# Raw-Bass fused graph-attention, residual and layernorm kernel: five hand-synchronised engine streams, split-float32r scores, a four-step pipelined loop

A Trainium2 kernel in raw Bass, reviewed for correctness before it was run.

## The reference

~~~python
import numpy as np
import jax
import jax.numpy as jnp
def _softmax(x, axis=-1):
    return jax.nn.softmax(x, axis=axis)
def _gelu(x):
    return jax.nn.gelu(x, approximate=True)
def _silu(x):
    return jax.nn.silu(x)
def _sigmoid(x):
    return jax.nn.sigmoid(x)
def _layernorm(x, axis=-1, eps=1e-05):
    m = jnp.mean(x, axis=axis, keepdims=True)
    v = jnp.var(x, axis=axis, keepdims=True)
    return (x - m) / jnp.sqrt(v + eps)
def _scatter_add(tgt, idx, src, axis=0):
    return tgt.at[idx].add(src)
def _segment_sum(src, seg, n):
    return jax.ops.segment_sum(src, seg, n)
kernel_name = 'mk_adj_resnorm_d1_adj_r2_4fe635'
def setup_inputs(seed: int=0):
    np.random.seed(seed)
    _w = jnp.asarray
    def _rec_inputs():
        import jax
        import jax.numpy as jnp
        _gk = jax.random.key(seed)
        x = 7.22e-05 + 1 * jax.random.normal(jax.random.fold_in(_gk, 1), (32, 256, 256), jnp.float32)
        _a = jax.random.bernoulli(jax.random.fold_in(_gk, 2), 0.0625, (32, 256, 256))
        _a = jnp.logical_or(_a, jnp.swapaxes(_a, -1, -2))
        _a = jnp.logical_or(_a, jnp.eye(256, dtype=bool))
        _af = _a.astype(jnp.float32)
        _af = _af * jax.random.uniform(jax.random.fold_in(_gk, 3), (32, 256, 256), jnp.float32, 0.05, 1)
        adj = _af
        return (x, adj)
    x, adj = _rec_inputs()
    def _L0_gnn_setup():
        import jax, jax.numpy as jnp
        import numpy as np
        EMBED_DIM = 256
        NUM_HEADS = 8
        HEAD_DIM = EMBED_DIM // NUM_HEADS
        SCALE = HEAD_DIM ** (-0.5)
        B, S = (16, 512)
        key = jax.random.key(seed)
        ks = jax.random.split(key, 12)
        init = lambda k, shape: jax.random.normal(k, shape, dtype=jnp.float32) * EMBED_DIM ** (-0.5)
        return {'x': jax.random.normal(ks[0], (B, S, EMBED_DIM), dtype=jnp.float32), 'adj_matrix': jax.random.uniform(ks[1], (B, S, S), dtype=jnp.float32), 'bond_matrix': jax.random.uniform(ks[2], (B, S, S), dtype=jnp.float32), 'Wq': init(ks[3], (EMBED_DIM, EMBED_DIM)), 'bq': jnp.zeros((EMBED_DIM,), jnp.float32), 'Wk': init(ks[4], (EMBED_DIM, EMBED_DIM)), 'bk': jnp.zeros((EMBED_DIM,), jnp.float32), 'Wv': init(ks[5], (EMBED_DIM, EMBED_DIM)), 'bv': jnp.zeros((EMBED_DIM,), jnp.float32), 'Wo': init(ks[6], (EMBED_DIM, EMBED_DIM)), 'bo': jnp.zeros((EMBED_DIM,), jnp.float32), 'seq_len': S}
    _L0_gnn_all = _L0_gnn_setup()
    _L0_gnn_in = {k: v for k, v in _L0_gnn_all.items() if k in ('Wq', 'bq', 'Wk', 'bk', 'Wv', 'bv', 'Wo', 'bo')}
    del _L0_gnn_all
    return {'x': x, 'adj': adj, 'L0_gnn_Wq': _L0_gnn_in['Wq'], 'L0_gnn_bq': _L0_gnn_in['bq'], 'L0_gnn_Wk': _L0_gnn_in['Wk'], 'L0_gnn_bk': _L0_gnn_in['bk'], 'L0_gnn_Wv': _L0_gnn_in['Wv'], 'L0_gnn_bv': _L0_gnn_in['bv'], 'L0_gnn_Wo': _L0_gnn_in['Wo'], 'L0_gnn_bo': _L0_gnn_in['bo']}
def reference(x, adj, L0_gnn_Wq, L0_gnn_bq, L0_gnn_Wk, L0_gnn_bk, L0_gnn_Wv, L0_gnn_bv, L0_gnn_Wo, L0_gnn_bo):
    import jax
    import jax.numpy as jnp
    def _L0_gnn_ref(x, adj_matrix, bond_matrix, Wq, bq, Wk, bk, Wv, bv, Wo, bo, seq_len):
        import jax, jax.numpy as jnp
        import numpy as np
        EMBED_DIM = 256
        NUM_HEADS = 8
        HEAD_DIM = EMBED_DIM // NUM_HEADS
        SCALE = HEAD_DIM ** (-0.5)
        B, S = (16, 512)
        b = x.shape[0]
        def proj(W, bias):
            y = jnp.einsum('bse,fe->bsf', x, W) + bias
            return y.reshape(b, seq_len, NUM_HEADS, HEAD_DIM).transpose(0, 2, 1, 3)
        q, k, v = (proj(Wq, bq), proj(Wk, bk), proj(Wv, bv))
        scores = jnp.einsum('bhqd,bhkd->bhqk', q, k) * SCALE
        mask = (adj_matrix + bond_matrix)[:, None, :, :]
        scores = scores * mask
        attn = jax.nn.softmax(scores, axis=-1)
        ctx = jnp.einsum('bhqk,bhkd->bhqd', attn, v)
        ctx = ctx.transpose(0, 2, 1, 3).reshape(b, seq_len, EMBED_DIM)
        return jnp.einsum('bse,fe->bsf', ctx, Wo) + bo
    x = _layernorm(x + _L0_gnn_ref(x, adj, adj, L0_gnn_Wq, L0_gnn_bq, L0_gnn_Wk, L0_gnn_bk, L0_gnn_Wv, L0_gnn_bv, L0_gnn_Wo, L0_gnn_bo, 256), axis=-1)
    return x
_drawn_inputs = setup_inputs
def setup_inputs(seed=0):
    import zlib
    import numpy as np
    out = dict(_drawn_inputs(seed))
    spreads = {'L0_gnn_bq': (0.0, 0.457),
     'L0_gnn_bk': (0.0, 0.57),
     'L0_gnn_bv': (0.0, 0.1),
     'L0_gnn_bo': (0.0, 0.1)}
    factors = {}
    for name, (base, spread) in spreads.items():
        noise = np.random.default_rng([zlib.crc32(name.encode()), seed]).standard_normal(out[name].shape)
        drawn = base * np.exp(spread * noise) if base else spread * noise
        out[name] = jnp.asarray(drawn.astype(out[name].dtype))
    for name, factor in factors.items():
        out[name] = (out[name] * factor).astype(out[name].dtype)
    return out
~~~

## The kernel

A first version; none has passed the check yet.

The kernel computes eight-head attention with multiplicative adjacency masking, the output projection, the residual and the layernorm for 32 graphs, software-pipelined over graphs. Keys and queries are cut into float32r high and low parts and stacked on 128 partitions, so one matmul forms all four partial products. Scores are formed twice, by row for the maximum and by column for the probabilities, and the maximum is subtracted on the PE by accumulating into the masked PSUM bank. Hand-placed counting semaphores order the five engines and the SP and ACT DMA streams.

~~~python
from contextlib import ExitStack
import concourse.bass as bass
from concourse import mybir
from concourse.alu_op_type import AluOpType as ALU
ACT = mybir.ActivationFunctionType
F32 = mybir.dt.float32
F32R = mybir.dt.float32r
BF16 = mybir.dt.bfloat16
P = 128
B, S, E = 32, 256, 256
H, D = 8, 32
T = S // P
J = P // D
PAIRS = B // 2
LOW = 64
ROWS = LOW + H
EPS = 1e-5
LOWEST = -3.4028234e38
BODY = 4
FIRST = 3
LOOPS = 6
KQ_SLOTS = {1: 0, 2: 1, 4: 2, 5: 3}
V_SLOTS = {1: 0, 5: 1}
COLUMN_BANKS = 3
BANK_AGE = {0: 2, 1: 2, 2: 5}
def build(nc, x, x_t, adj, adj_t, wq, wk, wv, wo, bq, bk, bv, bo, out):
    ctx = ExitStack()
    with ctx:
        def sb(name, shape, dt=F32):
            return ctx.enter_context(nc.sbuf_tensor(name, shape, dt))
        def bank(name):
            return ctx.enter_context(nc.psum_tensor(name, [P, 512], F32))
        def sem(name):
            return ctx.enter_context(nc.semaphore(name))
        xt = sb("xt", [P, 2, T, 2, S])
        xr = sb("xr", [P, 2, 2, T, E])
        adj_rows = sb("adj_rows", [P, 2, 2, T, S])
        adj_cols = sb("adj_cols", [P, 2, 2, T, S])
        w_q, w_k, w_v, w_o = (sb(f"w_{n}", [P, T, E]) for n in "qkvo")
        b_q, b_k, b_v = (sb(f"b_{n}", [P, T]) for n in "qkv")
        b_o = sb("b_o", [1, E])
        bias = sb("bias", [P, E])
        whole = sb("whole", [P, 2, 512])
        parts = sb("parts", [P, 2, 4, T * 512], F32R)
        stack = sb("stack", [P, 2, 2, J, T * 512], F32R)
        v = sb("v", [P, 2, 2, T, E])
        top = sb("top", [P, 2, T, H])
        cut_top = sb("cut_top", [P, 2, T, ROWS], F32R)
        shift = sb("shift", [ROWS, S], F32R)
        pick = sb("pick", [ROWS, H, P], F32R)
        unused = sb("unused", [P, 2, S], BF16)
        probs = sb("probs", [P, H, T * S])
        folded = sb("folded", [P, H, S])
        inverse = sb("inverse", [P, S])
        context = sb("context", [P, 2, S])
        y = sb("y", [P, T, E])
        stats = sb("stats", [P, T, 6])
        mean_var = sb("mean_var", [P, T, 2])
        scale = sb("scale", [P, 4, T])
        result = sb("result", [P, 2, T, E])
        ident = sb("ident", [P, P])
        ones = sb("ones", [P, P])
        draft = probs[0:ROWS, 0:2, :].rearrange("p a (b k) -> p (a b) k", k=P)
        row_bank = [bank(f"row_bank{n}") for n in range(2)]
        col_bank = [bank(f"col_bank{n}") for n in range(COLUMN_BANKS)]
        ctx_bank = bank("ctx_bank")
        proj_bank = bank("proj_bank")
        out_bank = bank("out_bank")
        weights_in = sem("weights_in")
        xt_in, x_in, adj_in, adj_t_in = sem("xt_in"), sem("x_in"), sem("adj_in"), sem("adj_t_in")
        stacked = [sem(f"stacked{j}") for j in range(J)]
        stored = sem("stored")
        cleared, drafted, constants = sem("cleared"), sem("drafted"), sem("constants")
        picked = sem("picked")
        bias_made, bias_ready = sem("bias_made"), sem("bias_ready")
        kq_made, kq_high, kq_low = sem("kq_made"), sem("kq_high"), sem("kq_low")
        v_made, v_ready = sem("v_made"), sem("v_ready")
        rows_made, rows_used = sem("rows_made"), sem("rows_used")
        top_high, top_cut, top_turned, shift_ready = (
            sem("top_high"), sem("top_cut"), sem("top_turned"), sem("shift_ready"))
        cols_made, masked, shifted, probs_ready = (
            sem("cols_made"), sem("masked"), sem("shifted"), sem("probs_ready"))
        folded_ready = sem("folded_ready")
        ctx_made, inverted, ctx_ready = sem("ctx_made"), sem("inverted"), sem("ctx_ready")
        out_made, y_ready, stats_ready, mean_ready = (
            sem("out_made"), sem("y_ready"), sem("stats_ready"), sem("mean_ready"))
        var_added, sd_inverted, scale_ready = sem("var_added"), sem("sd_inverted"), sem("scale_ready")
        x_ready, result_ready = sem("x_ready"), sem("result_ready")
        def flat(tile):
            return tile.rearrange("p a b c -> p (a b c)")
        out_d = out.rearrange("b (t p) e -> b p t e", p=P)
        def wait(eng, what, value):
            if not isinstance(value, int) or value > 0:
                eng.wait_ge(what, value)
        def head(pair, which, o, b):
            j, t = o // T, o % T
            return stack[:, pair % 2, which, j, t * 512 + b * S:t * 512 + (b + 1) * S]
        def stand_apart(eng):
            eng.wait_ge(cleared, 1)
        turn = []
        def run_steps(eng, step):
            for g in range(-3, FIRST):
                step(g, g)
            with eng.Fori(0, LOOPS) as u:
                turn.append(u)
                for k in range(FIRST, FIRST + BODY):
                    step(u * BODY + k, k)
            for g in range(FIRST + LOOPS * BODY, B + 2):
                step(g, g)
        def todo(g, k):
            loop = not isinstance(g, int)
            return {
                "rows": loop or 0 <= g + 1 < B,
                "cols": loop or 0 <= g < B,
                "before": loop or 0 <= g - 1 < B,
                "second": loop or 0 <= g - 2 < B,
                "kq": k % 2 == 1 and (loop or (g + 3) // 2 < PAIRS),
                "v": k % 2 == 0 and (loop or (g + 2) // 2 < PAIRS),
            }
        def half(g, k, add):
            return (g + add) // 2 if isinstance(g, int) else turn[-1] * (BODY // 2) + (k + add) // 2
        block = ctx.enter_context(nc.Block())
        @block.sync
        def _(sp):
            for tile, dram in ((w_k, wk), (w_q, wq), (w_v, wv), (w_o, wo)):
                sp.dma_start(tile[:], dram).then_inc(weights_in, 16)
            for tile, dram in ((b_q, bq), (b_k, bk), (b_v, bv), (b_o, bo)):
                sp.dma_start(tile[:], dram).then_inc(weights_in, 16)
            sp.dma_start(flat(xt[:, 0]), x_t[0]).then_inc(xt_in, 16)
            def step(g, k):
                if not todo(g, k)["kq"]:
                    return
                pair, kp = half(g, k, 3), (k + 3) // 2
                if not isinstance(g, int) or g + 5 < 2 * PAIRS:
                    wait(sp, v_made, 2 * pair)
                    sp.dma_start(flat(xt[:, (kp + 1) % 2]), x_t[pair + 1]).then_inc(xt_in, 16)
                for which in range(2):
                    wait(sp, kq_low, 4 * pair + 2 * which + 2)
                    for j in range(J):
                        wait(sp, cols_made, 8 * g + 2 * j + 2)
                        for group in range(J):
                            part = group % 2 if which == 0 else group // 2
                            sp.dma_start(stack[D * group:D * (group + 1), kp % 2, which, j, :].bitcast(F32),
                                         parts[D * j:D * (j + 1), kp % 2, 2 * which + part, :].bitcast(F32)
                                         ).then_inc(stacked[j], 16)
            run_steps(sp, step)
        @block.tensor
        def _(pe):
            def rows(n, kn, o):
                if o % T == 0:
                    pe.wait_ge(stacked[o // T], half(n, kn, -(kn % 2)) * (8 * 16) + 8 * 16)
                wait(pe, rows_used, 8 * n + o - 1)
                q, key = head(kn // 2, 1, o, kn % 2), head(kn // 2, 0, o, kn % 2)
                for t in range(T):
                    last = nc.tensor.matmul(row_bank[o % 2][:, t * S:(t + 1) * S], q[:, t * P:(t + 1) * P], key,
                                            start=(t == 0), stop=True, skip_group_check=True)
                last.then_inc(rows_made, 1)
            def cols(g, k, o):
                wait(pe, probs_ready, 8 * g + o - BANK_AGE.get(o, COLUMN_BANKS) + 1)
                q, key = head(k // 2, 1, o, k % 2), head(k // 2, 0, o, k % 2)
                for t in range(T):
                    last = nc.tensor.matmul(col_bank[o % COLUMN_BANKS][:, t * S:(t + 1) * S],
                                            key[:, t * P:(t + 1) * P], q,
                                            start=(t == 0), stop=True, skip_group_check=True)
                last.then_inc(cols_made, 1)
            def subtract_top(g, o):
                if o == 0:
                    pe.wait_ge(shift_ready, g + 1)
                pe.wait_ge(masked, 8 * g + o + 1)
                nc.tensor.matmul(col_bank[o % COLUMN_BANKS][:], pick[:, o, :],
                                 shift[:].unsqueeze(1).to_broadcast([ROWS, T, S]),
                                 start=False, stop=True, skip_group_check=True).then_inc(shifted, 1)
            def turn_top(g, k):
                pe.wait_ge(top_cut, g + 1)
                wait(pe, y_ready, g - 1)
                for t in range(T):
                    last = nc.tensor.transpose(out_bank[0:ROWS, t * P:(t + 1) * P],
                                               cut_top[:, k % 2, t, :].bitcast(F32), ident[:])
                last.then_inc(top_turned, 1)
            def project_kq(pair, kp, c):
                w = w_k if c < 2 else w_q
                if c == 0:
                    pe.wait_ge(xt_in, 16 * pair + 16)
                    wait(pe, v_ready, 2 * pair)
                else:
                    pe.wait_ge(kq_high, 4 * pair + c)
                for t in range(T):
                    last = nc.tensor.matmul(proj_bank[:], w[:, t, (c % 2) * P:(c % 2 + 1) * P],
                                            xt[:, kp % 2, t].rearrange("p b s -> p (b s)"),
                                            start=(t == 0), stop=(t == T - 1))
                last.then_inc(kq_made, 1)
            def project_v(pair, kp, b):
                if b == 0:
                    pe.wait_ge(kq_high, 4 * pair + 4)
                else:
                    pe.wait_ge(v_ready, 2 * pair + 1)
                for n in range(T):
                    for t in range(T):
                        last = nc.tensor.matmul(proj_bank[:, n * E:(n + 1) * E],
                                                xt[:, kp % 2, t, b, n * P:(n + 1) * P], w_v[:, t, :],
                                                start=(n == 0 and t == 0), stop=(t == T - 1),
                                                skip_group_check=True)
                last.then_inc(v_made, 1)
            def weigh_v(g, k, half_):
                if half_ == 0:
                    pe.wait_ge(v_ready, g + 1)
                wait(pe, ctx_ready, 2 * g + half_)
                pe.wait_ge(folded_ready, 4 * g + 2 * half_ + 2)
                heads = range(J * half_, J * half_ + J)
                for t in range(T):
                    for o in heads:
                        c = D * (o % J)
                        nc.tensor.matmul(ctx_bank[c:c + D, 0:S], v[:, (k // 2) % 2, k % 2, t, o * D:(o + 1) * D],
                                         probs[:, o, t * S:(t + 1) * S], start=(t == 0), stop=(t == T - 1),
                                         tile_position=(0, c))
                for o in heads:
                    c = D * (o % J)
                    last = nc.tensor.matmul(ctx_bank[c:c + D, S:2 * S], ones[:, 0:D], folded[:, o, :],
                                            start=True, stop=True, tile_position=(0, c))
                last.then_inc(ctx_made, 1)
            def project_out(g):
                pe.wait_ge(ctx_ready, 2 * g + 2)
                if isinstance(g, int) and g + 1 == B:
                    pe.wait_ge(y_ready, g)
                else:
                    pe.wait_ge(shift_ready, g + 2)
                for n in range(T):
                    for f in range(T):
                        last = nc.tensor.matmul(out_bank[:, n * E:(n + 1) * E], context[:, f, n * P:(n + 1) * P],
                                                w_o[:, f, :], start=(n == 0 and f == 0), stop=(f == T - 1),
                                                skip_group_check=True)
                last.then_inc(out_made, 1)
            pe.wait_ge(constants, 1)
            pe.wait_ge(weights_in, 8 * 16)
            nc.tensor.matmul(out_bank[:, 0:E], ones[0:1, :], b_o[:], start=True, stop=False)
            for f in range(T):
                last = nc.tensor.matmul(out_bank[:, 0:E], b_v[:, f:f + 1].to_broadcast([P, P]), w_o[:, f, :],
                                        start=False, stop=(f == T - 1))
            last.then_inc(bias_made, 1)
            pe.wait_ge(bias_ready, 1)
            pe.wait_ge(picked, 1)
            def step(g, k):
                do = todo(g, k)
                for o in range(H):
                    if do["rows"]:
                        rows(g + 1, k + 1, o)
                    if do["cols"]:
                        cols(g, k, o)
                    if o == 0:
                        if do["before"]:
                            subtract_top(g - 1, H - 1)
                        if do["cols"]:
                            turn_top(g, k)
                    elif do["cols"]:
                        subtract_top(g, o - 1)
                    if do["kq"] and o in KQ_SLOTS:
                        project_kq(half(g, k, 3), (k + 3) // 2, KQ_SLOTS[o])
                    if do["v"] and o in V_SLOTS:
                        project_v(half(g, k, 2), (k + 2) // 2, V_SLOTS[o])
                    if o == 3 and do["before"]:
                        weigh_v(g - 1, k - 1, 1)
                    if o == 6 and do["before"]:
                        project_out(g - 1)
                    if o == 7 and do["cols"]:
                        weigh_v(g, k, 0)
            run_steps(pe, step)
        @block.vector
        def _(dve):
            def reduce_rows(n, kn, o):
                if o == 0:
                    dve.wait_ge(adj_in, half(n, kn, -(kn % 2)) * 16 + 16)
                dve.wait_ge(rows_made, 8 * n + o + 1)
                stand_apart(dve)
                for t in range(T):
                    last = nc.vector.tensor_tensor_reduce(
                        unused[:, t, :], row_bank[o % 2][:, t * S:(t + 1) * S],
                        adj_rows[:, (kn // 2) % 2, kn % 2, t, :], 1.0, LOWEST, ALU.mult, ALU.max,
                        top[:, kn % 2, t, o:o + 1])
                last.then_inc(rows_used, 1)
            def cut_tops(n, kn):
                dve.wait_ge(rows_used, 8 * n + 8)
                high, low = cut_top[:, kn % 2, :, 0:H], cut_top[:, kn % 2, :, LOW:ROWS]
                nc.vector.tensor_scalar(high, top[:, kn % 2], -1.0, None, ALU.mult).then_inc(top_high, 1)
                dve.wait_ge(top_high, n + 1)
                nc.vector.scalar_tensor_tensor(low, top[:, kn % 2], -1.0, high.bitcast(F32),
                                               ALU.mult, ALU.subtract).then_inc(top_cut, 1)
            def mask_cols(g, k, o):
                if o == 0:
                    dve.wait_ge(adj_t_in, half(g, k, -(k % 2)) * 16 + 16)
                dve.wait_ge(cols_made, 8 * g + o + 1)
                tile = col_bank[o % COLUMN_BANKS][:]
                nc.vector.tensor_tensor(tile, tile, adj_cols[:, (k // 2) % 2, k % 2].rearrange("p t s -> p (t s)"),
                                        ALU.mult).then_inc(masked, 1)
            def invert(g, half_):
                dve.wait_ge(ctx_made, 2 * g + half_ + 1)
                nc.vector.reciprocal(inverse[:], ctx_bank[:, S:2 * S]).then_inc(inverted, 1)
            def scale_context(g, half_):
                dve.wait_ge(inverted, 2 * g + half_ + 1)
                wait(dve, out_made, g)
                nc.vector.tensor_tensor(context[:, half_, :], ctx_bank[:, 0:S], inverse[:],
                                        ALU.mult).then_inc(ctx_ready, 1)
            def add_residual(g, k):
                dve.wait_ge(out_made, g + 1)
                dve.wait_ge(x_ready, g + 1)
                wait(dve, result_ready, g)
                nc.vector.tensor_tensor(y[:].rearrange("p t e -> p (t e)"), out_bank[:],
                                        xr[:, (k // 2) % 2, k % 2].rearrange("p t e -> p (t e)"),
                                        ALU.add).then_inc(y_ready, 1)
            def row_stats(g):
                dve.wait_ge(y_ready, g + 1)
                for t in range(T):
                    last = nc.vector.bn_stats(stats[:, t, :], y[:, t, :])
                last.then_inc(stats_ready, 1)
            def aggregate(g):
                dve.wait_ge(stats_ready, g + 1)
                wait(dve, scale_ready, g)
                stand_apart(dve)
                for t in range(T):
                    last = nc.vector.bn_aggr(mean_var[:, t, :], stats[:, t, :])
                last.then_inc(mean_ready, 1)
            nc.vector.memset(cut_top[:].bitcast(F32), 0.0)
            nc.vector.memset(scale[:, 1, :], -0.5)
            nc.vector.memset(ones[:], 1.0).then_inc(cleared, 1)
            dve.wait_ge(cleared, 1)
            dve.wait_ge(drafted, 3)
            nc.vector.tensor_copy(pick[:], draft).then_inc(picked, 1)
            dve.wait_ge(bias_made, 1)
            nc.vector.tensor_copy(bias[:], out_bank[:, 0:E]).then_inc(bias_ready, 1)
            def step(g, k):
                do = todo(g, k)
                for o in range(H):
                    if do["rows"]:
                        reduce_rows(g + 1, k + 1, o)
                        if o == H - 1:
                            cut_tops(g + 1, k + 1)
                    if do["cols"]:
                        mask_cols(g, k, o)
                    if do["before"]:
                        if o == 0:
                            invert(g - 1, 0)
                        if o == 1:
                            scale_context(g - 1, 0)
                        if o == 4:
                            invert(g - 1, 1)
                        if o == 5:
                            scale_context(g - 1, 1)
                        if o == 7:
                            add_residual(g - 1, k - 1)
                    if do["second"]:
                        if o == 0:
                            row_stats(g - 2)
                        if o == 1:
                            aggregate(g - 2)
            run_steps(dve, step)
        @block.scalar
        def _(act):
            def load_masks(pair, kp):
                wait(act, masked, 16 * (pair - 1))
                act.dma_start(flat(adj_rows[:, kp % 2]), adj[pair]).then_inc(adj_in, 16)
                act.dma_start(flat(adj_cols[:, kp % 2]), adj_t[pair]).then_inc(adj_t_in, 16)
            def load_x(pair, kp):
                wait(act, y_ready, 2 * (pair - 1))
                act.dma_start(flat(xr[:, kp % 2]), x[pair]).then_inc(x_in, 16)
            def exp(g, k, o):
                act.wait_ge(shifted, 8 * g + o + 1)
                if o % J == 0:
                    wait(act, ctx_made, 2 * g - 1 + o // J)
                nc.scalar.activation(probs[:, o, :], col_bank[o % COLUMN_BANKS][:], ACT.Exp,
                                     scale=2.0 * float(D) ** -0.5).then_inc(probs_ready, 1)
            def copy_shift(g):
                act.wait_ge(top_turned, g + 1)
                nc.scalar.copy(shift[:], out_bank[0:ROWS, 0:S]).then_inc(shift_ready, 1)
            def cut_kq(pair, kp, c):
                act.wait_ge(kq_made, 4 * pair + c + 1)
                wait(act, kq_low, 4 * pair + c - 1)
                b = (b_k if c < 2 else b_q)[:, c % 2:c % 2 + 1]
                nc.scalar.activation(whole[:, c % 2, :], proj_bank[:], ACT.Identity, bias=b)
                nc.scalar.activation(parts[:, kp % 2, 2 * (c // 2), (c % 2) * 512:(c % 2 + 1) * 512],
                                     proj_bank[:], ACT.Identity, bias=b).then_inc(kq_high, 1)
            def copy_v(pair, kp, b):
                act.wait_ge(v_made, 2 * pair + b + 1)
                nc.scalar.copy(v[:, kp % 2, b].rearrange("p t e -> p (t e)"), proj_bank[:]).then_inc(v_ready, 1)
            def normalise(g, k):
                act.wait_ge(scale_ready, g + 1)
                wait(act, stored, 16 * (g - 1))
                for t in range(T):
                    last = nc.scalar.activation(result[:, k % 2, t, :], y[:, t, :], ACT.Identity,
                                                bias=scale[:, 3, t:t + 1], scale=scale[:, 2, t:t + 1])
                last.then_inc(result_ready, 1)
            def store(g, k):
                act.wait_ge(result_ready, g + 1)
                act.dma_start(out_d[g], result[:, k % 2]).then_inc(stored, 16)
            act.wait_ge(weights_in, 8 * 16)
            act.wait_ge(picked, 1)
            def step(g, k):
                do = todo(g, k)
                for o in range(H):
                    if o == 0:
                        if do["before"]:
                            exp(g - 1, k - 1, H - 1)
                        if do["cols"]:
                            copy_shift(g)
                        if do["v"]:
                            load_masks(half(g, k, 2), (k + 2) // 2)
                        if k % 2 == 1 and do["rows"]:
                            load_x(half(g, k, 1), (k + 1) // 2)
                    elif do["cols"]:
                        exp(g, k, o - 1)
                    if do["kq"] and o in KQ_SLOTS:
                        cut_kq(half(g, k, 3), (k + 3) // 2, KQ_SLOTS[o])
                    if do["v"] and o in V_SLOTS:
                        copy_v(half(g, k, 2), (k + 2) // 2, V_SLOTS[o])
                    if do["second"]:
                        if o == 4:
                            normalise(g - 2, k - 2)
                        if o == 5:
                            store(g - 2, k - 2)
            run_steps(act, step)
            act.wait_ge(stored, 16 * B)
        @block.gpsimd
        def _(pool):
            def low_kq(pair, kp, c):
                pool.wait_ge(kq_high, 4 * pair + c + 1)
                cut = slice((c % 2) * 512, (c % 2 + 1) * 512)
                nc.gpsimd.tensor_tensor(parts[:, kp % 2, 2 * (c // 2) + 1, cut], whole[:, c % 2, :],
                                        parts[:, kp % 2, 2 * (c // 2), cut].bitcast(F32),
                                        ALU.subtract).then_inc(kq_low, 1)
            def fold(g, i):
                pool.wait_ge(probs_ready, 8 * g + 2 * i + 2)
                wait(pool, ctx_made, 2 * g - 1 + i // 2)
                nc.gpsimd.tensor_tensor(folded[:, 2 * i:2 * i + 2, :], probs[:, 2 * i:2 * i + 2, 0:S],
                                        probs[:, 2 * i:2 * i + 2, S:2 * S], ALU.add).then_inc(folded_ready, 1)
            def add_bias(pair, kp, b):
                if b == 0:
                    pool.wait_ge(x_in, 16 * pair + 16)
                tile = xr[:, kp % 2, b]
                nc.gpsimd.tensor_tensor(tile, tile, bias[:].unsqueeze(1).to_broadcast([P, T, E]),
                                        ALU.add).then_inc(x_ready, 1)
            def make_scale(g):
                pool.wait_ge(mean_ready, g + 1)
                wait(pool, result_ready, g)
                stand_apart(pool)
                nc.gpsimd.tensor_scalar(scale[:, 0, :], mean_var[:, :, 1], EPS, 1.0, ALU.add,
                                        ALU.mult).then_inc(var_added, 1)
                pool.wait_ge(var_added, g + 1)
                nc.gpsimd.tensor_tensor(scale[:, 2, :], scale[:, 0, :], scale[:, 1, :],
                                        ALU.pow).then_inc(sd_inverted, 1)
                pool.wait_ge(sd_inverted, 2 * g + 1)
                nc.gpsimd.tensor_tensor(scale[:, 3, :], mean_var[:, :, 0], scale[:, 2, :],
                                        ALU.mult).then_inc(sd_inverted, 1)
                pool.wait_ge(sd_inverted, 2 * g + 2)
                stand_apart(pool)
                nc.gpsimd.tensor_scalar(scale[:, 3, :], scale[:, 3, :], -1.0, 0.0, ALU.mult,
                                        ALU.add).then_inc(scale_ready, 1)
            nc.gpsimd.memset(ident[:], 0.0)
            nc.gpsimd.memset(draft, 0.0).then_inc(drafted, 1)
            pool.wait_ge(drafted, 1)
            nc.gpsimd.affine_select(out=ident[:], in_=ident[:], compare_op=ALU.not_equal, fill=1.0, base=0,
                                    pattern=[[-1, P]], channel_multiplier=1)
            nc.gpsimd.affine_select(out=draft, in_=draft, compare_op=ALU.not_equal, fill=1.0, base=0,
                                    pattern=[[-1, H], [0, P]], channel_multiplier=1).then_inc(drafted, 1)
            pool.wait_ge(drafted, 2)
            nc.gpsimd.affine_select(out=draft, in_=draft, compare_op=ALU.not_equal, fill=1.0, base=-LOW,
                                    pattern=[[-1, H], [0, P]], channel_multiplier=1).then_inc(drafted, 1)
            pool.wait_ge(cleared, 1)
            pool.wait_ge(drafted, 3)
            pool.memset(folded[:, 0, 0:1], 0.0).then_inc(constants, 1)
            pool.wait_ge(bias_ready, 1)
            def step(g, k):
                do = todo(g, k)
                for o in range(H):
                    if do["before"] and o == 1:
                        fold(g - 1, 3)
                    if do["cols"] and o in (3, 5, 7):
                        fold(g, (o - 3) // 2)
                    if do["kq"] and o in KQ_SLOTS:
                        low_kq(half(g, k, 3), (k + 3) // 2, KQ_SLOTS[o])
                    if do["second"] and o == 2:
                        make_scale(g - 2)
                    if do["cols"] and k % 2 == 0 and o in (4, 6):
                        add_bias(half(g, k, 0), k // 2, (o - 4) // 2)
            run_steps(pool, step)
def kernel(x, adj, L0_gnn_Wq, L0_gnn_bq, L0_gnn_Wk, L0_gnn_bk, L0_gnn_Wv, L0_gnn_bv, L0_gnn_Wo, L0_gnn_bo):
    import numpy as np
    import concourse.bacc as bacc
    from concourse.bass_utils import run_bass_kernel_spmd
    def rows_in(w):
        return np.ascontiguousarray(w.transpose().reshape(T, P, -1).transpose(1, 0, 2))
    def by_tile(w):
        return w.reshape(J, T, D, -1).transpose(1, 0, 2, 3).reshape(w.shape)
    def pairs(a, order):
        a = a.reshape(PAIRS, 2, T, P, -1).transpose((0, 3, 1, 2, 4) if order == "b t" else (0, 3, 2, 1, 4))
        return np.ascontiguousarray(a.reshape(PAIRS, P, -1))
    x, adj = np.asarray(x), np.asarray(adj)
    wq, wk, wv, wo = (np.asarray(w) for w in (L0_gnn_Wq, L0_gnn_Wk, L0_gnn_Wv, L0_gnn_Wo))
    bq, bk, bv, bo = (np.asarray(b) for b in (L0_gnn_bq, L0_gnn_bk, L0_gnn_bv, L0_gnn_bo))
    data = {
        "x": pairs(x, "b t"),
        "x_t": pairs(x.transpose(0, 2, 1), "t b"),
        "adj": pairs(adj, "b t"),
        "adj_t": pairs(adj.transpose(0, 2, 1), "b t"),
        "wq": rows_in(by_tile(wq)),
        "wk": rows_in(by_tile(wk)),
        "wv": rows_in(wv),
        "wo": rows_in(wo),
        "bq": np.ascontiguousarray(by_tile(bq).reshape(T, P).transpose()),
        "bk": np.ascontiguousarray(by_tile(bk).reshape(T, P).transpose()),
        "bv": np.ascontiguousarray(bv.reshape(T, P).transpose()),
        "bo": bo.reshape(1, E),
    }
    nc = bacc.Bacc("TRN2", target_bir_lowering=False, num_devices=1)
    args = [nc.dram_tensor(f"in_{n}", a.shape, F32, kind="ExternalInput").ap() for n, a in data.items()]
    out = nc.dram_tensor("out", (B, S, E), F32, kind="ExternalOutput").ap()
    build(nc, *args, out)
    r = run_bass_kernel_spmd(nc, [{f"in_{n}": a for n, a in data.items()}], core_ids=[0])
    return r.results[0]["out"]
~~~

## The check

The check is the build for the chip, then a run in the instruction-level simulator with its race detector on. The run must end, and the outputs must be finite and agree with the reference within bounds. The ways it can end:

A. it passes
B. a data race: two accesses to the same memory (SBUF, PSUM or DRAM) that nothing orders, a PSUM bank conflict among them
C. a semaphore race: a wait that different increments can meet, or an increment or clear that is not ordered with a wait and can change what the wait sees
D. deadlock or hang: instructions wait on each other for ever, whether the build finds the cycle, the simulator stops, or the run times out
E. NaN or inf turns up in an output or on the way
F. wrong values: finite, but they differ from the reference by more than the check allows
G. a read of memory that was never written or still holds another tile's data, or an access out of bounds
H. the build refuses the kernel: no space, an operand or instruction that the hardware rules do not allow, or a check of the builder such as low-precision accumulation
I. the chip stops the program with an error

## The review, before the run

**Capacity.** The SBUF tensors sum to about 196,000 bytes per partition, below the usable 208 KiB. Eight PSUM banks are used, and about 44 semaphores. Safe.

**Layouts.** `by_tile` orders features as (t, j, d), matching `head()` and the `D * j` slices of `parts`. The part choices `group % 2` and `group // 2` give all four products. `bias` holds bo + Wo·bv, valid because the weights sum to one. Safe.

**col_bank.** Three banks serve eight heads. `BANK_AGE` gives 8g-2, 8g-1 and 8g-3 for o = 0, 1, 2, which are heads 6, 7 and 5 of the previous graph, the true previous users. `start=(t == 0)` clears the bank once and both halves then set their bits. `subtract_top` with `start=False` therefore adds to what DVE wrote, after `masked`. Safe.

**out_bank.** `turn_top(g)` waits `y_ready` g-1. `project_out(g-1)` waits `shift_ready` g+1, and the last graph waits `y_ready` instead. Safe.

**ctx_bank and proj_bank.** Every refill waits `ctx_ready`, `kq_high` or `v_ready`. The four column tiles use different quadrants. Safe.

**probs, folded, v, y, scale, shift, cut_top.** Each overwrite is ordered after its last reader, directly or through PE order. `copy_v` b=1 follows `weigh_v(g-1, 1)` because slot 5 comes after o == 3. Same-engine reads after writes have waits (`top_high`, `inverted`, `stats_ready`, `sd_inverted`). Safe.

**stack reuse.** SP waits `cols_made` 8g+2j+2, so the last reader of pair p-2, `cols(g, 2j+1)`, has finished. Safe for data.

**Deadlock.** Steps -3 to 33 were traced across the engines. Every wait is met by work earlier in the other streams. Loop counts agree: 6 + 24 + 7 steps.

**Numerics.** The row maximum is only a shift, and the low parts restore float32r precision. `cut_top` is fully cleared before the transpose reads it.

**DMA semaphores.** This is the doubtful area. The Trainium skill, "DMA: Bandwidth & Descriptors", says DMA completion is not FIFO per issuing engine. Two in-flight DMAs on one semaphore can together meet a wait meant for the first.

- `xt_in`: SP issues `x_t[0]`. At g = -3 the guard is `wait(sp, v_made, 2 * pair)` with value 0, which is skipped, so `x_t[1]` follows at once on the same semaphore. PE waits only for 16 while 32 increments are outstanding. Later, `x_t[p+1]` is issued after `v_made` 2p, which proves pair p-1 was consumed but not that `x_t[p]` has landed. PE's wait for 16p+16 is ambiguous for pair 0.
- `adj_t_in`: ACT issues `adj_t[p+1]` at step 2p, o = 0, after `masked` 16p. DVE's wait for `adj_t[p]` is in `mask_cols(2p, 0)`, which nothing orders before that issue.
- `stored`: `normalise(g)` waits 16(g-1) when g stores have been issued. Stores g-2 and g-1 may both be in flight, so the wait does not identify which buffer is free.
- `stacked[2]` and `stacked[3]`: at g = -1 all `cols_made` values are at most zero, so the waits vanish. SP can issue pair 1's first group after `kq_low` 6, reached through PE's o = 2. PE's waits for pair 0 on these two semaphores come at o = 4 and o = 6. Later steps are ordered by `cols_made`.

`adj_in` and `x_in` are ordered: each next load follows the consumer's wait through `masked` (for `adj[1]`, whose `masked` guard is 0, through `top_turned` in `copy_shift(0)`) or the fold and `weigh_v` chain.

If the detector treats DMAs of one queue as ordered, these places pass. If it follows the hardware rule, `xt_in` is reported first. Smaller risks are the build accepting float32r operands written through an F32-bitcast DMA, and GpSimd `ALU.pow`.

**Least trust:** `xt_in`, with `x_t[pair + 1]` launched before the wait for `x_t[pair]`.

Chances: A 31%, B 8%, C 43%, D 3%, E 1%, F 3%, G 1%, H 9%, I 1%.

Forecast: C.

## The result

The version failed with a semaphore race.

~~~text
SemaphoreRace: PE (I-381) waits for semaphore $101 xt_in >= 16, which can be met by SP (I-60) (incremented it to 16) and also by SP (I-61) (incremented it to 32): on hardware the wait may pass after either.
~~~

## The repair

A later version passed the same check. Against the failing version:

~~~diff
--- before.py
+++ after.py
@@ -5,7 +5,6 @@
 ACT = mybir.ActivationFunctionType
 F32 = mybir.dt.float32
 F32R = mybir.dt.float32r
-BF16 = mybir.dt.bfloat16
 P = 128
 B, S, E = 32, 256, 256
 H, D = 8, 32
@@ -48,7 +47,6 @@
         cut_top = sb("cut_top", [P, 2, T, ROWS], F32R)
         shift = sb("shift", [ROWS, S], F32R)
         pick = sb("pick", [ROWS, H, P], F32R)
-        unused = sb("unused", [P, 2, S], BF16)
         probs = sb("probs", [P, H, T * S])
         folded = sb("folded", [P, H, S])
         inverse = sb("inverse", [P, S])
@@ -67,9 +65,9 @@
         proj_bank = bank("proj_bank")
         out_bank = bank("out_bank")
         weights_in = sem("weights_in")
-        xt_in, x_in, adj_in, adj_t_in = sem("xt_in"), sem("x_in"), sem("adj_in"), sem("adj_t_in")
-        stacked = [sem(f"stacked{j}") for j in range(J)]
-        stored = sem("stored")
+        xt_in, x_in, adj_in, adj_t_in, stored = (
+            [sem(f"{name}{n}") for n in range(2)] for name in ("xt_in", "x_in", "adj_in", "adj_t_in", "stored"))
+        stacked = [[sem(f"stacked{n}_{j}") for j in range(J)] for n in range(2)]
         cleared, drafted, constants = sem("cleared"), sem("drafted"), sem("constants")
         picked = sem("picked")
         bias_made, bias_ready = sem("bias_made"), sem("bias_ready")
@@ -85,6 +83,7 @@
         out_made, y_ready, stats_ready, mean_ready = (
             sem("out_made"), sem("y_ready"), sem("stats_ready"), sem("mean_ready"))
         var_added, sd_inverted, scale_ready = sem("var_added"), sem("sd_inverted"), sem("scale_ready")
+        passed_dve, passed_pool = sem("passed_dve"), sem("passed_pool")
         x_ready, result_ready = sem("x_ready"), sem("result_ready")
         def flat(tile):
             return tile.rearrange("p a b c -> p (a b c)")
@@ -95,8 +94,8 @@
         def head(pair, which, o, b):
             j, t = o // T, o % T
             return stack[:, pair % 2, which, j, t * 512 + b * S:t * 512 + (b + 1) * S]
-        def stand_apart(eng):
-            eng.wait_ge(cleared, 1)
+        def stand_apart(eng, passed):
+            eng.sem_inc(passed, 1)
         turn = []
         def run_steps(eng, step):
             for g in range(-3, FIRST):
@@ -119,6 +118,8 @@
             }
         def half(g, k, add):
             return (g + add) // 2 if isinstance(g, int) else turn[-1] * (BODY // 2) + (k + add) // 2
+        def nth(pair, kp):
+            return pair // 2 if isinstance(pair, int) else turn[-1] + kp // 2
         block = ctx.enter_context(nc.Block())
         @block.sync
         def _(sp):
@@ -126,14 +127,14 @@
                 sp.dma_start(tile[:], dram).then_inc(weights_in, 16)
             for tile, dram in ((b_q, bq), (b_k, bk), (b_v, bv), (b_o, bo)):
                 sp.dma_start(tile[:], dram).then_inc(weights_in, 16)
-            sp.dma_start(flat(xt[:, 0]), x_t[0]).then_inc(xt_in, 16)
+            sp.dma_start(flat(xt[:, 0]), x_t[0]).then_inc(xt_in[0], 16)
             def step(g, k):
                 if not todo(g, k)["kq"]:
                     return
                 pair, kp = half(g, k, 3), (k + 3) // 2
                 if not isinstance(g, int) or g + 5 < 2 * PAIRS:
                     wait(sp, v_made, 2 * pair)
-                    sp.dma_start(flat(xt[:, (kp + 1) % 2]), x_t[pair + 1]).then_inc(xt_in, 16)
+                    sp.dma_start(flat(xt[:, (kp + 1) % 2]), x_t[pair + 1]).then_inc(xt_in[(kp + 1) % 2], 16)
                 for which in range(2):
                     wait(sp, kq_low, 4 * pair + 2 * which + 2)
                     for j in range(J):
@@ -142,13 +143,13 @@
                             part = group % 2 if which == 0 else group // 2
                             sp.dma_start(stack[D * group:D * (group + 1), kp % 2, which, j, :].bitcast(F32),
                                          parts[D * j:D * (j + 1), kp % 2, 2 * which + part, :].bitcast(F32)
-                                         ).then_inc(stacked[j], 16)
+                                         ).then_inc(stacked[kp % 2][j], 16)
             run_steps(sp, step)
         @block.tensor
         def _(pe):
             def rows(n, kn, o):
                 if o % T == 0:
-                    pe.wait_ge(stacked[o // T], half(n, kn, -(kn % 2)) * (8 * 16) + 8 * 16)
+                    pe.wait_ge(stacked[(kn // 2) % 2][o // T], nth(half(n, kn, -(kn % 2)), kn // 2) * (8 * 16) + 8 * 16)
                 wait(pe, rows_used, 8 * n + o - 1)
                 q, key = head(kn // 2, 1, o, kn % 2), head(kn // 2, 0, o, kn % 2)
                 for t in range(T):
@@ -180,7 +181,7 @@
             def project_kq(pair, kp, c):
                 w = w_k if c < 2 else w_q
                 if c == 0:
-                    pe.wait_ge(xt_in, 16 * pair + 16)
+                    pe.wait_ge(xt_in[kp % 2], nth(pair, kp) * 16 + 16)
                     wait(pe, v_ready, 2 * pair)
                 else:
                     pe.wait_ge(kq_high, 4 * pair + c)
@@ -268,13 +269,13 @@
         def _(dve):
             def reduce_rows(n, kn, o):
                 if o == 0:
-                    dve.wait_ge(adj_in, half(n, kn, -(kn % 2)) * 16 + 16)
+                    dve.wait_ge(adj_in[(kn // 2) % 2], nth(half(n, kn, -(kn % 2)), kn // 2) * 16 + 16)
                 dve.wait_ge(rows_made, 8 * n + o + 1)
-                stand_apart(dve)
-                for t in range(T):
+                stand_apart(dve, passed_dve)
+                for t in range(T):
+                    tile = row_bank[o % 2][:, t * S:(t + 1) * S]
                     last = nc.vector.tensor_tensor_reduce(
-                        unused[:, t, :], row_bank[o % 2][:, t * S:(t + 1) * S],
-                        adj_rows[:, (kn // 2) % 2, kn % 2, t, :], 1.0, LOWEST, ALU.mult, ALU.max,
+                        tile, tile, adj_rows[:, (kn // 2) % 2, kn % 2, t, :], 1.0, LOWEST, ALU.mult, ALU.max,
                         top[:, kn % 2, t, o:o + 1])
                 last.then_inc(rows_used, 1)
             def cut_tops(n, kn):
@@ -286,7 +287,7 @@
                                                ALU.mult, ALU.subtract).then_inc(top_cut, 1)
             def mask_cols(g, k, o):
                 if o == 0:
-                    dve.wait_ge(adj_t_in, half(g, k, -(k % 2)) * 16 + 16)
+                    dve.wait_ge(adj_t_in[(k // 2) % 2], nth(half(g, k, -(k % 2)), k // 2) * 16 + 16)
                 dve.wait_ge(cols_made, 8 * g + o + 1)
                 tile = col_bank[o % COLUMN_BANKS][:]
                 nc.vector.tensor_tensor(tile, tile, adj_cols[:, (k // 2) % 2, k % 2].rearrange("p t s -> p (t s)"),
@@ -314,7 +315,7 @@
             def aggregate(g):
                 dve.wait_ge(stats_ready, g + 1)
                 wait(dve, scale_ready, g)
-                stand_apart(dve)
+                stand_apart(dve, passed_dve)
                 for t in range(T):
                     last = nc.vector.bn_aggr(mean_var[:, t, :], stats[:, t, :])
                 last.then_inc(mean_ready, 1)
@@ -356,11 +357,11 @@
         def _(act):
             def load_masks(pair, kp):
                 wait(act, masked, 16 * (pair - 1))
-                act.dma_start(flat(adj_rows[:, kp % 2]), adj[pair]).then_inc(adj_in, 16)
-                act.dma_start(flat(adj_cols[:, kp % 2]), adj_t[pair]).then_inc(adj_t_in, 16)
+                act.dma_start(flat(adj_rows[:, kp % 2]), adj[pair]).then_inc(adj_in[kp % 2], 16)
+                act.dma_start(flat(adj_cols[:, kp % 2]), adj_t[pair]).then_inc(adj_t_in[kp % 2], 16)
             def load_x(pair, kp):
                 wait(act, y_ready, 2 * (pair - 1))
-                act.dma_start(flat(xr[:, kp % 2]), x[pair]).then_inc(x_in, 16)
+                act.dma_start(flat(xr[:, kp % 2]), x[pair]).then_inc(x_in[kp % 2], 16)
             def exp(g, k, o):
                 act.wait_ge(shifted, 8 * g + o + 1)
                 if o % J == 0:
@@ -382,14 +383,14 @@
                 nc.scalar.copy(v[:, kp % 2, b].rearrange("p t e -> p (t e)"), proj_bank[:]).then_inc(v_ready, 1)
             def normalise(g, k):
                 act.wait_ge(scale_ready, g + 1)
-                wait(act, stored, 16 * (g - 1))
+                wait(act, stored[k % 2], half(g, k, -(k % 2)) * 16)
                 for t in range(T):
                     last = nc.scalar.activation(result[:, k % 2, t, :], y[:, t, :], ACT.Identity,
                                                 bias=scale[:, 3, t:t + 1], scale=scale[:, 2, t:t + 1])
                 last.then_inc(result_ready, 1)
             def store(g, k):
                 act.wait_ge(result_ready, g + 1)
-                act.dma_start(out_d[g], result[:, k % 2]).then_inc(stored, 16)
+                act.dma_start(out_d[g], result[:, k % 2]).then_inc(stored[k % 2], 16)
             act.wait_ge(weights_in, 8 * 16)
             act.wait_ge(picked, 1)
             def step(g, k):
@@ -416,7 +417,8 @@
                         if o == 5:
                             store(g - 2, k - 2)
             run_steps(act, step)
-            act.wait_ge(stored, 16 * B)
+            for n in range(2):
+                act.wait_ge(stored[n], 16 * (B // 2))
         @block.gpsimd
         def _(pool):
             def low_kq(pair, kp, c):
@@ -432,14 +434,14 @@
                                         probs[:, 2 * i:2 * i + 2, S:2 * S], ALU.add).then_inc(folded_ready, 1)
             def add_bias(pair, kp, b):
                 if b == 0:
-                    pool.wait_ge(x_in, 16 * pair + 16)
+                    pool.wait_ge(x_in[kp % 2], nth(pair, kp) * 16 + 16)
                 tile = xr[:, kp % 2, b]
                 nc.gpsimd.tensor_tensor(tile, tile, bias[:].unsqueeze(1).to_broadcast([P, T, E]),
                                         ALU.add).then_inc(x_ready, 1)
             def make_scale(g):
                 pool.wait_ge(mean_ready, g + 1)
                 wait(pool, result_ready, g)
-                stand_apart(pool)
+                stand_apart(pool, passed_pool)
                 nc.gpsimd.tensor_scalar(scale[:, 0, :], mean_var[:, :, 1], EPS, 1.0, ALU.add,
                                         ALU.mult).then_inc(var_added, 1)
                 pool.wait_ge(var_added, g + 1)
@@ -449,7 +451,7 @@
                 nc.gpsimd.tensor_tensor(scale[:, 3, :], mean_var[:, :, 0], scale[:, 2, :],
                                         ALU.mult).then_inc(sd_inverted, 1)
                 pool.wait_ge(sd_inverted, 2 * g + 2)
-                stand_apart(pool)
+                stand_apart(pool, passed_pool)
                 nc.gpsimd.tensor_scalar(scale[:, 3, :], scale[:, 3, :], -1.0, 0.0, ALU.mult,
                                         ALU.add).then_inc(scale_ready, 1)
             nc.gpsimd.memset(ident[:], 0.0)
~~~

## Why

**The fault.** SP starts the first load before its step loop with `sp.dma_start(flat(xt[:, 0]), x_t[0]).then_inc(xt_in, 16)`. The first step has g = -3 and k = -3. Since `k % 2 == 1` and `(g + 3) // 2` is 0, `todo` sets "kq", with pair = 0 and kp = 0.

The guard `g + 5 < 2 * PAIRS` reads 2 < 32 and holds. `wait(sp, v_made, 2 * pair)` has value 0, so the helper emits no wait. SP therefore starts `x_t[1]` into `xt[:, 1]` at once, on the same `xt_in`.

On PE, the wait in `project_kq` for c == 0 is `pe.wait_ge(xt_in, 16 * pair + 16)`. A value of 16 means pair 0, which PE reaches in step -3 at o == 1. Nothing orders the second load after this wait.

This matches the message. I-60 takes the count to 16 and is the load of `x_t[0]`. I-61 takes it to 32 and is the load of `x_t[1]`. I-381 waits for 16 while both may be in flight. A DMA's increment of 16 is a sum of increments from engines that finish independently, so 16 can be made up from parts of both loads.

A later load can still be in flight at the wait after the first pair. SP starts `x_t[p+1]` after `v_made` reaches 2p. That shows pair p-1 was projected, not that PE has passed its wait for pair p. Only the last pair has no later load behind it.

**The repair.** These lines remove the reported race:
- The list that makes `xt_in` two semaphores.
- `.then_inc(xt_in[0], 16)` and `.then_inc(xt_in[(kp + 1) % 2], 16)`.
- `pe.wait_ge(xt_in[kp % 2], nth(pair, kp) * 16 + 16)`, with the helper `nth`.

Each buffer half now has its own count. `x_t[p+2]` goes to the same semaphore as `x_t[p]`, and SP starts it only after `v_made` reaches 2p+2. By then PE has projected V of pair p, which follows its wait for pair p. So at each wait, the only increments not yet accounted for are those of the awaited load. The race is cured, not silenced.

In the loop, `nth` gives `turn[-1] + kp // 2`. At k = 3, pair is 2u+3 and kp is 3, so both forms give u+1. At k = 5, pair is 2u+4 and kp is 4, so both give u+2.

**Same pattern elsewhere.** By the code, four other semaphores had the fault, and the repair splits them too:
- `stored`: `normalise(g)` waits 16(g-1) with g stores already started.
- `adj_t_in`: `adj_t[p+1]` can start before `mask_cols(2p, 0)` waits.
- `stacked[2]` and `stacked[3]`: in step -1 the `cols_made` values are at most 0.

No run shows these reported on their own, because the first finding is the only one printed. `adj_in` and `x_in` appear ordered by other waits, so their split looks unneeded for this fault (not run).

**Unrelated lines.** The removal of `unused` and `BF16`, with the in-place output in `row_bank`, does not touch `xt_in`. Nor do `passed_dve` and `passed_pool`, which are incremented and never waited on in the lines shown. The evidence does not say whether the check needs any of these.

The repair was run only as a whole. The part of the repair that answers the printed message is the `xt_in` split alone (not run).

## On a chip

Yes, it could do harm: PE could start `project_kq` on a half of `xt` that has not fully landed and compute keys from stale bytes, with no error. This rests on the Trainium skill, "DMA: Bandwidth & Descriptors", which reports stale partitions on trn2 when two DMAs in flight shared one semaphore, gone once each buffer had its own. This kernel was not shown running on a chip.

## The review in hindsight

The review named both the cause and the letter. The deciding step was to evaluate the guard at its first trip: "`wait(sp, v_made, 2 * pair)` with value 0, which is skipped, so `x_t[1]` follows at once on the same semaphore." It then set the waited value against the increments outstanding: "PE waits only for 16 while 32 increments are outstanding." Those two numbers reappear in the tool's message.

It also asked, for each DMA semaphore except `weights_in`, whether the next transfer can start before the wait for the earlier one has passed. That separated `adj_in` and `x_in` from `adj_t_in`, `stored` and part of `stacked`. The repair splits every one of these, including the two it called ordered; no run shows whether those two needed it.

One question stayed open: "If the detector treats DMAs of one queue as ordered, these places pass". That kept 31% on a pass. The result settles it for the two SP loads on `xt_in`: the detector does not accept order of issue on one engine as order of completion.

## What to carry to other kernels

For every semaphore that DMAs increment, ask at each wait whether a later DMA on the same semaphore can already be in flight. If it can, and nothing orders it after the transfers that the wait counts or after a wait for the same count, the count does not say which transfer landed, so give each buffer slot its own semaphore and count its uses, and check that the next load into a slot is ordered after the wait for the slot's previous load. Evaluate guard waits at the first trips: a helper that drops waits of value 0 can let the second load follow the first at once. Waiting until an older buffer has been consumed does not show that the newest load has been waited for.
